# A change to a kernel

A Trainium2 kernel in raw Bass. Each change is traced through the code before it is run; then its result is given, and at the end why.

## The inputs

From the reference program:

~~~python
kernel_name = 'mk_hybrid_d1_jaxref_r4_0144c8'
~~~

The reference program's inputs, by name, type and shape:

~~~text
L0_attn_a_x: float32 [8, 1024, 256]
L0_attn_a_W_qkv: float32 [768, 256]
L0_attn_a_b_qkv: float32 [768]
L0_attn_a_W_o: float32 [256, 256]
L0_attn_a_b_o: float32 [256]
L0_attn_b_W_qkv: float32 [256, 768]
L0_attn_b_W_out: float32 [256, 256]
L0_attn_b_b_out: float32 [256]
L0_ffn_w_gate: float32 [704, 256]
L0_ffn_w_up: float32 [704, 256]
L0_ffn_w_down: float32 [256, 704]
~~~

## The kernel

This version passes the check below. Parts that the changes do not touch are left out, as marked.

~~~python
from contextlib import ExitStack
import numpy as np
import concourse.bass as bass
from concourse import mybir
F32 = mybir.dt.float32
BF16 = mybir.dt.bfloat16
ALU = mybir.AluOpType
ACT = mybir.ActivationFunctionType
AX = mybir.AxisListType
P = 128
BATCH, T, D = 8, 1024, 256
H, DH = 16, 16
F = 704
BLK = 16
TOK = BATCH * T
NT = TOK // P
DC = D // P
QT = T // P
HQ = 4
NG = H // HQ
NQ = BATCH * NG
EPS = 1e-5
SCALE = DH ** -0.5
NEG = -1e30
WINDOW, STRIDE = 128, 64
F_CHUNKS = [(0, 128), (128, 128), (256, 128), (384, 128), (512, 96), (608, 96)]
# ... lines 27 to 31 left out
UP = float(2 ** 22)
# ... lines 33 to 36 left out
        self.half = pair
# ... lines 38 to 41 left out
        def at(lag):
            t = s - lag
            return Tile(t // 2, t % 2) if 0 <= t < count else None
# ... lines 45 to 52 left out
def need(eng, sem, value):
    if isinstance(value, int) and value <= 0:
        return
    eng.wait_ge(sem, value)
# ... lines 57 to 60 left out
def sums_of(o_dram, b):
    return by_tile(o_dram.rearrange("g (h r) t -> (g h) r t", r=2 * DH)[:, DH, :], b)
class Core:
    def __init__(self, nc, ctx):
        self.nc, self.ctx, self.named = nc, ctx, {}
    def sb(self, name, shape, dt=F32):
        return self.ctx.enter_context(self.nc.sbuf_tensor(name, shape, dt))
    def sem(self, name):
        if name not in self.named:
            self.named[name] = self.ctx.enter_context(self.nc.semaphore(name))
        return self.named[name]
# ... lines 72 to 80 left out
            @block.gpsimd
            def _(pool):
                for first, end in runs:
                    pool.sem_clear(range(first, end))
    def sems(self, name, n=2):
        return [self.sem(f"{name}{i}") for i in range(n)]
def blocks(ap):
# ... lines 88 to 94 stand in the diff
        rows = {"g": WROWS, "u": WROWS, "d": P}
        cols = {"g": 8 * D, "u": 8 * D, "d": 2 * F}
        w, v2, mag, sum_ = ({k: sb(f"{nm}_{k}", [rows[k], cols[k]]) for k in "gud"} for nm in ("w", "wv2", "wm", "ws"))
        amax, s22, rinv = ({k: sb(f"{nm}_{k}", [rows[k], cols[k] // BLK]) for k in "gud"}
                           for nm in ("wa", "wsc", "wr"))
        loaded = {k: core.sem(f"w_loaded_{k}") for k in "gud"}
        consts = core.sem("consts_loaded")
        steps = {k: core.sem(f"w_steps_{k}") for k in "gud"}
        mag_made = core.sem("w_mag_made")
# ... lines 104 to 109 stand in the diff
                for c in range(DC):
                    turns.append((k, a * D + c * P, P, dst[:, c, a * WROWS:(a + 1) * WROWS]))
        for a in range(2):
            for c, (c0, cw) in enumerate(F_CHUNKS):
                turns.append(("d", a * F + c0, cw, wdT[0:cw, c, a * P:(a + 1) * P]))
        with nc.Block() as block:
            @block.sync
            def _(sp):
                for k, src, parts in (("g", w_gate, 8), ("u", w_up, 8), ("d", w_down, 2)):
                    sp.dma_start(w[k][:, :].rearrange("p (a k) -> p a k", a=parts),
                                 src.rearrange("(a p) k -> p a k", p=rows[k])).then_inc(loaded[k], 16)
                for dst, src in const_loads:
                    sp.dma_start(dst, src).then_inc(consts, 16)
                sp.wait_ge(consts, 16 * len(const_loads))
            @block.scalar
            def _(act):
                for i, k in enumerate("gud"):
                    act.wait_ge(steps[k], 4)
                    nc.scalar.activation(mag[k][:, :], v2[k][:, :], ACT.Abs, scale=UP).then_inc(mag_made, 1)
                for i, (k, c0, cw, dst) in enumerate(turns):
                    act.wait_ge(turned, i + 1)
                    src = bank[0:cw, i % 8, 0:rows[k]]
                    nc.scalar.activation(dst, src, ACT.Copy).then_inc(copied, 1)
            def scaled_back(eng, k):
                eng.tensor_tensor(blocks(w[k][:, :]), blocks(v2[k][:, :]), spread(s22[k][:, :]),
# ... lines 135 to 140 stand in the diff
            @block.vector
            def _(dve):
                def scale(k):
                    dve.wait_ge(loaded[k], 16)
                    nc.vector.tensor_reduce(amax[k][:, :], blocks(w[k][:, :]), AX.X, ALU.max,
                                            apply_absolute_value=True).then_inc(steps[k], 1)
                    dve.wait_ge(steps[k], 1)
                    nc.vector.tensor_scalar(s22[k][:, :], amax[k][:, :], UP / 6.0, 1e-12 * UP, ALU.mult,
# ... lines 149 to 152 left out
                    nc.vector.scalar_tensor_tensor(blocks(v2[k][:, :]), blocks(w[k][:, :]), TIE_DOWN,
                                                   spread(rinv[k][:, :]), ALU.mult, ALU.mult).then_inc(steps[k], 1)
                def round_to_grid(k):
                    dve.wait_ge(mag_made, "gud".index(k) + 1)
                    nc.vector.scalar_tensor_tensor(sum_[k][:, :], mag[k][:, :], 1.0, v2[k][:, :], ALU.max,
                                                   ALU.add).then_inc(steps[k], 1)
                    dve.wait_ge(steps[k], 5)
                    nc.vector.scalar_tensor_tensor(v2[k][:, :], mag[k][:, :], 1.0, sum_[k][:, :], ALU.max,
                                                   ALU.subtract, reverse1=True).then_inc(steps[k], 1)
                scale("g")
                scale("u")
                round_to_grid("g")
                scale("d")
                round_to_grid("u")
# ... lines 167 to 172 stand in the diff
                for i, (k, c0, cw, dst) in enumerate(turns):
                    pe.wait_ge(quantised[k], 1)
                    if i >= 8:
                        pe.wait_ge(copied, i - 7)
                    r = rows[k]
                    nc.tensor.transpose(bank[0:cw, i % 8, 0:r], w[k][:, c0:c0 + cw],
                                        ident[0:r, 0:r]).then_inc(turned, 1)
def project_stage(nc, core, bank, name, x_dram, w_sb, bias_sb, rope_dram, ident, parts_dram, v_dram):
    NU, W = TOK // (2 * P), 2 * P
    rope = rope_dram is not None
    with ExitStack() as mem:
        def sb(nm, shape, dt=F32):
            return [mem.enter_context(nc.sbuf_tensor(f"{name}_{nm}{i}", shape, dt)) for i in range(2)]
        xin, xn = sb("xin", [P, 2, D]), sb("xn", [P, 2, D])
        st, mv = sb("st", [P, 2, 6]), sb("mv", [P, 2, 2])
        var, rstd = sb("var", [P, 2]), sb("rstd", [P, 2])
        half = sb("mhalf", [P, 2])[0]
        xT = sb("xT", [P, DC, 2, P])
        qk, vs = sb("qk", [P, 2, 2 * D]), sb("vs", [P, 2, D])
        part = [sb(f"part{j}_", [P, 4, W], BF16) for j in range(3)]
        rest = sb("rest", [P, 4, W])
        if rope:
            tab = sb("tab", [P, 2, 2 * DH])
            straight, rot = sb("straight", [P, 2, 2 * D]), sb("rot", [P, 2, 2 * D])
        ps_xT = bank[:, 0, :].rearrange("p (c a t) -> p c a t", c=DC, a=2)
        ps_qk = bank[:, 1:3, :]
        ps_v = bank[:, 3, :].rearrange("p (a n) -> p a n", a=2)
        ps_qkT = bank[:, 4:6, :].rearrange("p b (c a t) -> p (b c) a t", c=2, a=2)
        s = {k: core.sem(f"{name[0]}_{k}") for k in (
# ... lines 202 to 204 left out
        x_loaded, tab_loaded = core.sems(f"{name[0]}_x_loaded"), core.sems(f"{name[0]}_tab_loaded")
        v_stored = core.sems(f"{name[0]}_v_stored")
        part_stored = [core.sems(f"{name[0]}_part{j}_stored") for j in range(3)]
        LOAD, NORM, TURN, MUL, TURN_QK, CUT, STORE = range(7)
# ... lines 209 to 214 left out
        with nc.Block() as block:
            @block.sync
            def _(sp):
                def step(at):
                    if (k := at(LOAD)):
                        need(sp, s["xn_ready"], k.t - 1)
                        sp.dma_start(xin[k.p][:, :, :], x_v[k.t]).then_inc(x_loaded[k.p], 16)
# ... lines 222 to 237 left out
            def _(pool):
                nc.gpsimd.memset(half[:, :], -0.5).then_inc(s["const_ready"], 1)
                pool.wait_ge(s["const_ready"], 1)
                def step(at):
                    if rope and (k := at(TURN_QK)):
                        pool.wait_ge(s["qk_taken"], k.t + 1)
                        need(pool, s["qkT_turned"], k.t - 1)
                        nc.gpsimd.tensor_tensor(qk[k.p][:, :, :], straight[k.p][:, :, :], rot[k.p][:, :, :],
                                                ALU.add).then_inc(s["qk_ready"], 1)
                    if (k := at(NORM)):
                        pool.wait_ge(s["var_ready"], k.t + 1)
                        nc.gpsimd.tensor_tensor(rstd[k.p][:, :], var[k.p][:, :], half[:, :],
                                                ALU.pow).then_inc(s["rstd_ready"], 1)
                    if (k := at(CUT)):
                        pool.wait_ge(s["part1_ready"], k.t + 1)
                        need(pool, part_stored[2][k.p], k.half * 16)
                        nc.gpsimd.tensor_tensor(part[2][k.p][:, :, :], rest[k.p][:, :, :], part[1][k.p][:, :, :],
                                                ALU.subtract).then_inc(s["part2_ready"], 1)
                pipeline(pool, NU, STORE, step)
            @block.vector
            def _(dve):
                def take_qk(m):
                    dve.wait_ge(s["qk_done"], m.t + 1)
                    if not rope:
                        need(dve, s["qkT_turned"], m.t - 1)
                        nc.vector.tensor_tensor(
                            qk[m.p][:, :, :], ps_qk, bias_sb[:, 0:2 * D].unsqueeze(1).to_broadcast([P, 2, 2 * D]),
                            ALU.add).then_inc(s["qk_ready"], 1)
                        return
                    dve.wait_ge(tab_loaded[m.p], (m.half + 1) * 16)
# ... lines 268 to 276 left out
                    nc.vector.tensor_tensor(
                        straight[m.p][:, :, :].rearrange("p a (h d) -> p a h d", d=DH),
                        ps_qk.rearrange("p a (h d) -> p a h d", d=DH),
                        head_wide(tab[m.p][:, :, 0:DH], DH), ALU.mult).then_inc(s["qk_taken"], 1)
                def step(at):
                    if (k := at(NORM)):
                        dve.wait_ge(x_loaded[k.p], (k.half + 1) * 16)
                        for a in range(2):
                            nc.vector.bn_stats(st[k.p][:, a, :], xin[k.p][:, a, :]).then_inc(s["stats_steps"], 1)
                    if (c := at(CUT)):
# ... lines 287 to 290 left out
                        nc.vector.tensor_tensor(rest[c.p][:, :, :], ps_qkT.rearrange("p c a t -> p c (a t)"),
                                                part[0][c.p][:, :, :], ALU.subtract).then_inc(s["rest_ready"], 1)
                    if k:
                        if not c:
                            dve.wait_ge(s["stats_steps"], k.t * 4 + 2)
                        for a in range(2):
                            nc.vector.bn_aggr(mv[k.p][:, a, :], st[k.p][:, a, :]).then_inc(s["stats_steps"], 1)
                        dve.wait_ge(s["stats_steps"], k.t * 4 + 4)
                        need(dve, s["rstd_ready"], k.t - 1)
                        nc.vector.tensor_scalar(var[k.p][:, :], mv[k.p][:, :, 1], EPS, None,
                                                ALU.add).then_inc(s["var_ready"], 1)
                        dve.wait_ge(s["rstd_ready"], k.t + 1)
# ... lines 303 to 306 left out
                        ins.then_inc(s["xn_ready"], 1)
                    if (m := at(MUL)):
                        take_qk(m)
                    if m and not rope:
                        dve.wait_ge(s["v_done"], m.t + 1)
                        need(dve, v_stored[m.p], m.half * 16)
                        nc.vector.tensor_tensor(
                            vs[m.p][:, :, :], ps_v, bias_sb[:, 2 * D:3 * D].unsqueeze(1).to_broadcast([P, 2, D]),
                            ALU.add).then_inc(s["v_ready"], 1)
# ... lines 316 to 339 left out
            def _(pe):
                def step(at):
                    if (k := at(TURN)):
                        pe.wait_ge(s["xn_ready"], k.t + 1)
# ... lines 344 to 396 left out
BANKS = 3
PROBS = 4
# ... lines 399 to 405 left out
        for n, (h, st) in enumerate(zip(heads, streams)):
# ... lines 407 to 433 left out
        after = [("exp", i - BANKS)] if i >= BANKS else ["rows"]
# ... lines 435 to 441 left out
def attend_stage(nc, core, bank, name, parts_dram, v_dram, o_dram, rden_dram, ident, ident_b, mask):
    with ExitStack() as mem:
        def sb(nm, shape, dt=F32, n=2):
            return [mem.enter_context(nc.sbuf_tensor(f"{name}_{nm}{i}", shape, dt)) for i in range(n)]
# ... lines 446 to 453 left out
        left = sb("left", [HQ * QT, P])[0]
        s = {k: core.sem(f"{name[0]}_{k}") for k in (
# ... lines 456 to 478 left out
        with nc.Block() as block:
            @block.sync
            def _(sp):
# ... lines 482 to 508 left out
                def invert_sums():
                    for q in range(2):
                        sp.wait_ge(o_stored[q], 16 * (BATCH - 1) * NG // 2)
                    for b in range(BATCH - 1):
                        sp.dma_start(den[:, b, :], sums_of(o_dram, b)).then_inc(s["den_loaded"], 16)
                    for b in range(BATCH - 1):
                        sp.wait_ge(s["rden_ready"], b + 1)
                        sp.dma_start(by_tile(rden_dram, b), den[:, b, :]).then_inc(s["rden_stored"], 16)
# ... lines 517 to 529 left out
                sp.wait_ge(s["rden_stored"], 16 * (BATCH - 1))
# ... lines 531 to 554 left out
            def _(dve):
                def maxima(b, g):
                    n, p = b * NG + g, g % 2
                    for i, (heads, q, k0, kw, second) in enumerate(MAX_UNITS):
                        src = ps_m[i % BANKS][:, 0:len(heads) * kw].rearrange("p (h k) -> p h k", k=kw)
                        dst = (nmax2[p][:, heads[0]:heads[-1] + 1, q - 4] if second
                               else nmax[p][:, heads[0]:heads[-1] + 1, q])
                        dve.wait_ge(s["max_scores"], upto(b, g, N_MAX, i + 1))
                        nc.vector.tensor_reduce(dst, src, AX.X, ALU.max, negate=True).then_inc(s["max_taken"], 1)
# ... lines 564 to 567 left out
                    src = ps_m[i % BANKS][0:HQ * QT, 0:P]
# ... lines 569 to 572 left out
                    nc.vector.tensor_copy(r[:, 0, :], src).then_inc(s["rows_steps"], 1)
                    dve.wait_ge(s["rows_steps"], n * 2 + 1)
                    nc.vector.tensor_tensor(left[:, :], src, r[:, 0, :], ALU.subtract).then_inc(s["max_taken"], 1)
                    dve.wait_ge(s["max_taken"], upto(b, g, N_MAX, N_MAX))
                    nc.vector.tensor_copy(r[:, 1, :], left[:, :]).then_inc(s["rows_steps"], 1)
                    dve.wait_ge(s["rows_steps"], n * 2 + 2)
                    nc.vector.tensor_tensor(r[:, 2, :], left[:, :], r[:, 1, :],
                                            ALU.subtract).then_inc(s["rows_ready"], 1)
                maxima(0, 0)
                batches(dve, lambda b, g, more: maxima(*following(b, g)) if more else None)
                dve.wait_ge(s["den_loaded"], 16 * (BATCH - 1))
                for b in range(BATCH - 1):
                    nc.vector.reciprocal(den[:, b, :], den[:, b, :]).then_inc(s["rden_ready"], 1)
            @block.scalar
            def _(act):
                def group(b, g, more):
                    n = b * NG + g
                    for i, (k, c, heads, q0, w) in enumerate(EXP_UNITS):
# ... lines 591 to 593 left out
                        src = ps_e[i % BANKS][:, 0:len(heads) * w].rearrange("p (h t) -> p h t", t=w)
                        dst = prob[k % PROBS][:, heads[0]:heads[-1] + 1, q0:q0 + w]
# ... lines 596 to 681 left out
FAR = NGLOB - 4
# ... lines 683 to 699 left out
        after = [("exp", i - 2)] if i > 1 else ["rows"]
# ... lines 701 to 709 left out
def attend_sparse_stage(nc, core, bank, name, parts_dram, v_dram, o_dram, rden_dram, ident, ident_b,
                        masks_dram, own_dram):
    with ExitStack() as mem:
        def sb(nm, shape, dt=F32, n=2):
            return [mem.enter_context(nc.sbuf_tensor(f"{name}_{nm}{i}", shape, dt)) for i in range(n)]
# ... lines 715 to 730 left out
        left = sb("left", [HQ * QT, P], n=1)[0]
        mask = {k: sb(f"mask_{k}", [P, w], BF16, n=1)[0] for k, w in MASK_WIDTHS.items()}
        s = {k: core.sem(f"{name[0]}_{k}") for k in (
# ... lines 734 to 777 left out
        with nc.Block() as block:
            @block.sync
            def _(sp):
# ... lines 781 to 819 left out
                def invert_sums():
                    for q in range(2):
                        sp.wait_ge(o_stored[q], 16 * (BATCH - 1) * NG // 2)
                    for b in range(BATCH - 1):
                        sp.dma_start(den[:, b, :], sums_of(o_dram, b)).then_inc(s["den_loaded"], 16)
                    for b in range(BATCH - 1):
                        sp.wait_ge(s["rden_ready"], b + 1)
                        sp.dma_start(by_tile(rden_dram, b), den[:, b, :]).then_inc(s["rden_stored"], 16)
# ... lines 828 to 840 left out
                sp.wait_ge(s["rden_stored"], 16 * (BATCH - 1))
# ... lines 842 to 844 left out
            def _(pool):
# ... lines 846 to 854 left out
                def make_vd(b, g):
# ... lines 856 to 859 left out
                    nc.gpsimd.tensor_tensor(vd[g % 2][:, :, :], vt[g % 2][:, :, :].rearrange("p d h -> p h d"),
                                            own[:, :, :], ALU.mult).then_inc(s["vd_made"], 1)
# ... lines 862 to 884 left out
            def _(dve):
                def maxima(b, g, i):
                    n, p, unit = b * NG + g, g % 2, NEAR_MAX[i]
                    dve.wait_ge(s["max_scores"], n * NB_MAX + i + 1)
                    if unit:
                        heads, q, k0, kw = unit
                        src = ps_m[i % 2][:, 0:2 * kw].rearrange("p (h k) -> p h k", k=kw)
                        dst = nmax[p][:, heads[0]:heads[-1] + 1, q]
                    else:
                        src = ps_m[i % 2][:, 0:HQ * (QT - 2) * FAR].rearrange("p (h q k) -> p h q k", h=HQ, k=FAR)
                        dst = nfar[p][:, :, :]
                    nc.vector.tensor_reduce(dst, src, AX.X, ALU.max, negate=True).then_inc(s["max_taken"], 1)
# ... lines 897 to 900 left out
                def cut_rows(b, g, _):
                    n, p, i = b * NG + g, g % 2, NB_MAX - 1
                    src = ps_m[i % 2][0:HQ * QT, 0:P]
# ... lines 904 to 907 left out
                    nc.vector.tensor_copy(r[:, 0, :], src).then_inc(s["rows_steps"], 1)
                    dve.wait_ge(s["rows_steps"], n * 2 + 1)
                    nc.vector.tensor_tensor(left[:, :], src, r[:, 0, :], ALU.subtract).then_inc(s["max_taken"], 1)
                    dve.wait_ge(s["max_taken"], n * NB_MAX + NB_MAX)
                    nc.vector.tensor_copy(r[:, 1, :], left[:, :]).then_inc(s["rows_steps"], 1)
                    dve.wait_ge(s["rows_steps"], n * 2 + 2)
                    nc.vector.tensor_tensor(r[:, 2, :], left[:, :], r[:, 1, :],
                                            ALU.subtract).then_inc(s["rows_ready"], 1)
                def global_maxima(b, g, _):
# ... lines 917 to 920 left out
                    nc.vector.tensor_scalar(gneg[p][:, :], gmax[p][:, :], SCALE, None,
                                            ALU.mult).then_inc(s["g_max"], 1)
# ... lines 923 to 929 left out
                dve.wait_ge(s["den_loaded"], 16 * (BATCH - 1))
                for b in range(BATCH - 1):
                    nc.vector.reciprocal(den[:, b, :], den[:, b, :]).then_inc(s["rden_ready"], 1)
            @block.scalar
            def _(act):
                def exp_unit(b, g, i):
# ... lines 936 to 943 left out
                    if w:
                        src = ps_e[i % 2][:, 0:2 * w[0]].rearrange("p (h t) -> p h t", h=2)
                        dst = prob[k % PROBS][:, h:h + 2, 0:w[0]]
                    else:
                        src, dst = ps_e[i % 2], pfar[g % 2][:, h * 4 * P:(h + 1) * 4 * P]
                    nc.scalar.activation(dst, src, ACT.Exp, scale=SCALE).then_inc(s["exp_done"], 1)
                def global_exp(b, g, _):
                    act.wait_ge(s["g_max"], b * NG + g + 1)
                    nc.scalar.activation(pg[:, :], ps_g, ACT.Exp, bias=gneg[g % 2][:, :],
                                         scale=SCALE).then_inc(s["g_exp"], 1)
                def global_copy(b, g, _):
                    act.wait_ge(s["g_turned"], b * NG + g + 1)
                    for c in range(2):
                        half = slice(c * QT // 2, (c + 1) * QT // 2)
# ... lines 958 to 972 left out
            def _(pe):
# ... lines 974 to 995 left out
                def turn_max(b, g, _):
# ... lines 997 to 999 left out
                    nc.tensor.transpose(ps_m[i % 2][0:HQ * QT, 0:P], nmax[g % 2][:, :, :].rearrange("p h q -> p (h q)"),
                                        ident[:, :]).then_inc(s["max_scores"], 1)
# ... lines 1002 to 1076 left out
def sparse_masks():
# ... lines 1078 to 1083 left out
    seen = {
        "own": np.tile(c <= a, 2),
        "near": np.tile(np.hstack([(c > a) | (c % STRIDE == 0), c <= a]), 2),
        "far": np.tile(far_key < 2 * (far_tile - 1), (P, 1)),
        "glob": t <= every32,
        "keys": (every32 % STRIDE == 0) & ((key_tile < t // P - 1) | ((key_tile == t // P - 1) & (key_in <= t % P))),
    }
    assert all(seen[k].shape == (P, w) for k, w in MASK_WIDTHS.items())
# ... lines 1092 to 1109 stand in the diff
        hq, hT = sb("hq", [P, F]), sb("hT", [P, len(F_CHUNKS), P])
        q = {}
        for kind, n in (("x", D), ("h", F)):
            for nm, w in (("v2", n), ("mag", n), ("sum", n), ("amax", n // BLK), ("s22", n // BLK),
                          ("rinv", n // BLK)):
                q[kind, nm] = sb(f"{kind}_{nm}", [P, w], n=1)[0]
        ps_t, ps_y = bank[:, 0, :], bank[:, 1, 0:D]
# ... lines 1117 to 1132 stand in the diff
        def tiled(d):
            return d.rearrange("(t p) d -> t p d", p=P)
        with nc.Block() as block:
            @block.sync
            def _(sp):
                sp.dma_start(den[:, :], sums_of(o_dram, BATCH - 1)).then_inc(s["den_loaded"], 16)
                def step(at):
                    if (k := at(LOAD)):
                        if isinstance(k.t, int) and k.t == 3:
                            sp.wait_ge(s["rden_ready"], 1)
                            sp.dma_start(by_tile(rden_dram, BATCH - 1), den[:, :]).then_inc(s["rden_stored"], 16)
                        if isinstance(k.t, int) and k.t == 7:
                            sp.wait_ge(s["rden_stored"], 16)
                        need(sp, s["on_ready"], k.t - 1)
                        for c in range(DC):
                            heads = slice(c * H // DC, (c + 1) * H // DC)
# ... lines 1149 to 1155 stand in the diff
                        sp.dma_start(tiled(x1_dram)[k.t], x1[k.p][:, :]).then_inc(x1_stored[k.p], 16)
                    if (k := at(X1_LOAD)):
                        sp.wait_ge(x1_stored[k.p], (k.half + 1) * 16)
                        need(sp, s["x2_ready"], k.t - 1)
                        sp.dma_start(x1_back[k.p][:, :], tiled(x1_dram)[k.t]).then_inc(x1_loaded[k.p], 16)
                    if (k := at(STORE)):
                        sp.wait_ge(s["x2_ready"], k.t + 1)
                        sp.dma_start(tiled(out_dram)[k.t], x2[k.p][:, :]).then_inc(x2_stored[k.p], 16)
                pipeline(sp, NT, STORE, step)
# ... lines 1165 to 1167 left out
            def _(pool):
                nc.gpsimd.memset(mhalf[:, :], -0.5).then_inc(s["const_ready"], 1)
                pool.wait_ge(s["const_ready"], 1)
                def scaled_back(kind, dst, k):
                    pool.wait_ge(s[f"{kind}_scaled"], k.t * 2 + 2)
                    need(pool, s[f"{kind}q_turned"], k.t - 1)
                    nc.gpsimd.tensor_tensor(blocks(dst), blocks(q[kind, "v2"][:, :]), spread(q[kind, "s22"][:, :]),
                                            ALU.mult).then_inc(s[f"{kind}q_ready"], 1)
# ... lines 1176 to 1186 stand in the diff
                                                ALU.pow).then_inc(s["rstd_ready"], 1)
                    if (k := at(QUANT_H)):
                        scaled_back("h", hq[k.p][:, :], k)
                pipeline(pool, NT, STORE, step)
            @block.vector
# ... lines 1192 to 1198 stand in the diff
                    dve.wait_ge(s[f"{kind}_steps"], t * 4 + 1)
                    need(dve, s[f"{kind}q_ready"], t)
                    nc.vector.tensor_scalar(b(kind, "s22"), b(kind, "amax"), UP / 6.0, 1e-12 * UP, ALU.mult,
                                            ALU.max).then_inc(s[f"{kind}_steps"], 1)
                def block_rinv(kind, t):
                    dve.wait_ge(s[f"{kind}_steps"], t * 4 + 2)
                    nc.vector.reciprocal(b(kind, "rinv"), b(kind, "s22")).then_inc(s[f"{kind}_steps"], 1)
                def block_value(kind, src, t):
                    dve.wait_ge(s[f"{kind}_steps"], t * 4 + 3)
                    nc.vector.scalar_tensor_tensor(blocks(b(kind, "v2")), blocks(src), TIE_DOWN,
                                                   spread(b(kind, "rinv")), ALU.mult,
                                                   ALU.mult).then_inc(s[f"{kind}_scaled"], 1)
                def round_up(kind, t):
                    dve.wait_ge(s[f"{kind}_mag"], t + 1)
                    nc.vector.scalar_tensor_tensor(b(kind, "sum"), b(kind, "mag"), 1.0, b(kind, "v2"), ALU.max,
                                                   ALU.add).then_inc(s[f"{kind}_steps"], 1)
                def round_off(kind, t):
                    dve.wait_ge(s[f"{kind}_steps"], t * 4 + 4)
                    nc.vector.scalar_tensor_tensor(b(kind, "v2"), b(kind, "mag"), 1.0, b(kind, "sum"), ALU.max,
                                                   ALU.subtract, reverse1=True).then_inc(s[f"{kind}_scaled"], 1)
                def step(at):
# ... lines 1220 to 1226 stand in the diff
                        need(dve, x2_stored[y.p], y.half * 16)
                        nc.vector.tensor_tensor(x2[y.p][:, :], ps_y, x1_back[y.p][:, :],
                                                ALU.add).then_inc(s["x2_ready"], 1)
                    if hh:
                        dve.wait_ge(s["silu_ready"], hh.t + 1)
                        dve.wait_ge(s["up_done"], hh.t + 1)
# ... lines 1233 to 1238 stand in the diff
                        dve.wait_ge(o_loaded[o.p], (o.half + 1) * 16 * 2 * DC)
                        need(dve, s["proj_done"], o.t - 1)
                        nc.vector.tensor_tensor(onT[o.p][:, :, :], onum[o.p][:, :, :], rden[o.p][:, :, :],
# ... lines 1242 to 1286 stand in the diff
                def step(at):
                    if (k := at(UP_)):
                        act.wait_ge(s["gate_done"], k.t + 1)
# ... lines 1290 to 1314 stand in the diff
                def wide(out, w, k):
                    for b in range(2):
                        for c in range(DC):
                            ins = nc.tensor.matmul(out[:, b, :], xqT[k.p][:, c, :],
                                                   w[:, c, b * F // 2:(b + 1) * F // 2],
                                                   start=(c == 0), stop=(c == DC - 1))
                    return ins
                def step(at):
                    if (k := at(UP_)):
                        pe.wait_ge(s["xq_copied"], k.t + 1)
                        need(pe, s["silu_ready"], k.t)
                        wide(ps_g, wgT, k).then_inc(s["gate_done"], 1)
                    if (k := at(PROJ)):
                        pe.wait_ge(s["on_ready"], k.t + 1)
# ... lines 1329 to 1336 stand in the diff
                        need(pe, s["h_ready"], k.t)
                        wide(ps_u, wuT, k).then_inc(s["up_done"], 1)
                    if (k := at(TURN_X)):
                        pe.wait_ge(s["xq_ready"], k.t + 1)
                        need(pe, s["xq_copied"], k.t)
                        for c in range(DC):
                            ins = nc.tensor.transpose(ps_t[:, c * P:(c + 1) * P], xq[k.p][:, c * P:(c + 1) * P],
                                                      ident[:, :])
                        ins.then_inc(s["xq_turned"], 1)
                    if (k := at(TURN_H)):
                        pe.wait_ge(s["hq_ready"], k.t + 1)
                        need(pe, s["hq_copied"], k.t * 2)
                        for c, (c0, cw) in enumerate(F_CHUNKS):
                            ins = nc.tensor.transpose(ps_h[0:cw, c, :], hq[k.p][:, c0:c0 + cw], ident[:, :])
                        ins.then_inc(s["hq_turned"], 1)
                    if (k := at(DOWN)):
                        pe.wait_ge(s["hq_copied"], k.t * 2 + 2)
                        ahead = at(PROJ)
                        if ahead:
                            pe.wait_ge(s["x1_ready"], ahead.t + 1)
                        else:
                            need(pe, s["x2_ready"], k.t)
                        for c, (c0, cw) in enumerate(F_CHUNKS):
                            ins = nc.tensor.matmul(ps_y, hT[k.p][0:cw, c, :], wdT[0:cw, c, :], start=(c == 0),
                                                   stop=(c == len(F_CHUNKS) - 1))
                        ins.then_inc(s["down_done"], 1)
                pipeline(pe, NT, STORE, step)
def build(nc, x, A_w, A_b, A_wo, A_bo, B_w, B_wo, B_bo, w_gate, w_up, w_down, ident_d, identb_d, mask_d,
# ... lines 1365 to 1367 left out
    parts = [dram(f"parts_{l}", (3, 2 * D, TOK), BF16) for l in "AB"]
    v = [dram(f"v_{l}", (TOK, D)) for l in "AB"]
    o = [dram(f"o_{l}", (NG, P, TOK)) for l in "AB"]
    rden = [dram(f"rden_{l}", (H, TOK)) for l in "AB"]
    x1 = [dram(f"x1_{l}", (TOK, D)) for l in "AB"]
    x_mid = dram("x_mid", (TOK, D))
    xf, outf = x.rearrange("b t d -> (b t) d"), out.rearrange("b t d -> (b t) d")
    with ExitStack() as ctx:
        core = Core(nc, ctx)
        bank = ctx.enter_context(nc.psum_tensor("bank", [P, 8, 512], F32))
        ident, ident_b = core.sb("ident", [P, P]), core.sb("ident_b", [P, P], BF16)
        mask_sb = core.sb("mask_sb", [P, P], BF16)
        w_sb, wo_sb, bo_sb = ([core.sb(f"{n}{l}", sh) for l in "AB"]
                              for n, sh in (("w_sb", [P, DC, 3 * D]), ("wo_sb", [P, DC, D]), ("bo_sb", [P, D])))
        b_sb = core.sb("b_sb", [P, 3 * D])
        wgT, wuT = core.sb("wgT", [P, DC, F]), core.sb("wuT", [P, DC, F])
        wdT = core.sb("wdT", [P, len(F_CHUNKS), D])
        loads = [(ident[:, :], ident_d), (ident_b[:, :], identb_d),
                 (mask_sb[:, :], mask_d),
                 (b_sb[:, :], A_b.partition_broadcast(P))]
        for i, (w, wo, bo) in enumerate(((A_w, A_wo, A_bo), (B_w, B_wo, B_bo))):
# ... lines 1389 to 1395 stand in the diff
                core.zero_semaphores()
            project_stage(nc, core, bank, f"p{nm}", src, w_sb[i], b_sb if i == 0 else None,
                          None if i == 0 else rope_d, ident, parts[i], v[i])
            if i == 0:
                attend_stage(nc, core, bank, f"a{nm}", parts[i], v[i], o[i], rden[i], ident, ident_b, mask_sb)
# ... lines 1401 to 1408 stand in the diff
    mask = np.where(seen, 0.0, NEG)
    half = DH // 2
    inv_freq = (1.0 / 10000.0 ** (np.arange(half, dtype=np.float32) / half)).astype(np.float32)
    ang = np.arange(T, dtype=np.float32)[:, None] * inv_freq[None, :]
    cos = np.repeat(np.cos(ang), 2, axis=1)
    sin = np.repeat(np.sin(ang), 2, axis=1) * np.tile([-1.0, 1.0], half)
    rope = np.tile(np.concatenate([cos, sin], axis=1), (BATCH, 1)).astype(np.float32)
    return np.eye(P, dtype=np.float32), mask, rope
def kernel(**inputs):
# ... lines 1418 to 1422 left out
    ident, mask, rope = constants()
    smasks, own = sparse_masks()
    def heads_inside(w):
        qk, v = w[..., :2 * D], w[..., 2 * D:]
        v = v.reshape(v.shape[:-1] + (NG, HQ, DH)).swapaxes(-1, -2).reshape(v.shape)
        return np.ascontiguousarray(np.concatenate([qk, v], axis=-1))
    arrays = {
# ... lines 1430 to 1432 left out
        "w_gate": a["L0_ffn_w_gate"], "w_up": a["L0_ffn_w_up"], "w_down": a["L0_ffn_w_down"],
        "ident_d": ident, "identb_d": ident.astype(ml_dtypes.bfloat16),
# ... lines 1435 to 1443 left out
~~~

## The check

Each version is built for the chip and then run in the instruction-level simulator with its race detector on. The run must end, and the outputs must be finite and agree with the reference within bounds. A version can fail by a data race, a semaphore race, a deadlock, NaN or inf, wrong values, a read of memory that it has not written, or a refusal by the build. The simulator fills memory that was never written with NaN and refuses most reads of bytes that still belong to an earlier tile.

## Change 1, to the kernel above

~~~diff
--- before.py
+++ after.py
@@ -88,7 +88,7 @@
     return ap.rearrange("p (b k) -> p b k", k=BLK)
 def spread(ap):
     return ap.unsqueeze(2).to_broadcast([ap.shape[0], ap.shape[1], BLK])
-def weight_stage(nc, core, bank, const_loads, w_gate, w_up, w_down, ident, wgT, wuT, wdT):
+def weight_stage(nc, core, bank, const_loads, w_gate, w_up, w_down, ident, wgT, wuT, wdT, bo_sb, brow, pick):
     with ExitStack() as mem:
         def sb(name, shape, dt=F32):
             return mem.enter_context(nc.sbuf_tensor(name, shape, dt))
@@ -104,6 +104,10 @@
         quantised = {k: core.sem(f"w_quantised_{k}") for k in "gud"}
         turned = core.sem("w_turned")
         copied = core.sem("w_copied")
+        cleared = core.sem("w_rows_cleared")
+        bias_steps = core.sem("w_bias_steps")
+        whole = [sb(f"bias_bf{j}", [P, D], BF16) for j in range(2)]
+        left = sb("bias_left", [P, D])
         turns = []
         for k, dst in (("g", wgT), ("u", wuT)):
             for a in range(8):
@@ -135,6 +139,13 @@
                                   ALU.mult).then_inc(quantised[k], 1)
             @block.gpsimd
             def _(pool):
+                for row in brow:
+                    nc.gpsimd.memset(row[:, :], 0.0).then_inc(cleared, 1)
+                nc.gpsimd.memset(pick[:, :], 0.0).then_inc(cleared, 1)
+                pool.wait_ge(cleared, 3)
+                for j in range(3):
+                    nc.gpsimd.memset(pick[32 * j:32 * j + 1, :], 1.0).then_inc(cleared, 1)
+                pool.wait_ge(cleared, 6)
                 for k in "gu":
                     pool.wait_ge(steps[k], 6)
                     scaled_back(nc.gpsimd, k)
@@ -167,6 +178,21 @@
                 round_to_grid("d")
                 dve.wait_ge(steps["d"], 6)
                 scaled_back(nc.vector, "d")
+                dve.wait_ge(consts, 16 * len(const_loads))
+                dve.wait_ge(cleared, 6)
+                for l in range(2):
+                    nc.vector.tensor_copy(brow[l][0:1, :], bo_sb[l][0:1, :])
+                    nc.vector.tensor_copy(whole[0][:, :], bo_sb[l][:, :]).then_inc(bias_steps, 1)
+                    dve.wait_ge(bias_steps, l * 4 + 1)
+                    nc.vector.tensor_tensor(left[:, :], bo_sb[l][:, :], whole[0][:, :],
+                                            ALU.subtract).then_inc(bias_steps, 1)
+                    dve.wait_ge(bias_steps, l * 4 + 2)
+                    nc.vector.tensor_copy(brow[l][32:33, :], left[32:33, :])
+                    nc.vector.tensor_copy(whole[1][:, :], left[:, :]).then_inc(bias_steps, 1)
+                    dve.wait_ge(bias_steps, l * 4 + 3)
+                    nc.vector.tensor_tensor(brow[l][64:65, :], left[64:65, :], whole[1][64:65, :],
+                                            ALU.subtract).then_inc(bias_steps, 1)
+                    dve.wait_ge(bias_steps, l * 4 + 4)
             @block.tensor
             def _(pe):
                 pe.wait_ge(consts, 16 * len(const_loads))
@@ -1092,18 +1118,20 @@
     masks = np.where(np.hstack([seen[k] for k in MASK_WIDTHS]), 0.0, NEG)
     own = (r[:, None] // 32 == r[None, :] // 32).astype(np.float32)
     return masks, own
-def feed_stage(nc, core, bank, name, o_dram, rden_dram, x_dram, x1_dram, out_dram, wo_sb, bo_sb, ident, wgT, wuT, wdT):
+def feed_stage(nc, core, bank, name, o_dram, rden_dram, x_dram, x1_dram, out_dram, wo_sb, brow, pick, ident,
+               wgT, wuT, wdT):
     with ExitStack() as mem:
         def sb(nm, shape, dt=F32, n=2):
             return [mem.enter_context(nc.sbuf_tensor(f"{name}_{nm}{i}", shape, dt)) for i in range(n)]
         NBX, NBH = D // BLK, F // BLK
         den = sb("den", [P, P], n=1)[0]
         onum, rden = sb("onum", [P, DC, P]), sb("rden", [P, DC, P])
-        xin, xb, x1, x1_back, x2 = (sb(n, [P, D]) for n in ("xin", "xb", "x1_", "x1b", "x2_"))
+        xin, x1, x1_back, x2 = (sb(n, [P, D]) for n in ("xin", "x1_", "x1b", "x2_"))
         onT = sb("onT", [P, DC, P])
         st, mv, var, rstd = sb("st", [P, 6]), sb("mv", [P, 2]), sb("var", [P, 1]), sb("rstd", [P, 1])
+        shift = sb("shift", [P, 1])
         mhalf = sb("mhalf", [P, 1])[0]
-        xn = sb("xn", [P, D])[0]
+        xn = sb("xn", [P, D])
         xq, xqT = sb("xq", [P, D]), sb("xqT", [P, DC, P])
         gate = sb("gate", [P, F])
         h = sb("h", [P, F])[0]
@@ -1117,16 +1145,16 @@
         ps_g, ps_u = bank[:, 2:4, 0:F // 2], bank[:, 4:6, 0:F // 2]
         ps_h = bank[:, 6:8, :].rearrange("p b (c t) -> p (b c) t", t=P)
         s = {k: core.sem(f"{name[0]}_{k}") for k in (
-            "const_ready", "xb_ready", "den_loaded", "rden_ready", "rden_stored", "on_ready",
-            "proj_done", "x1_ready", "norm_steps", "var_ready", "rstd_ready", "xn_ready",
+            "const_ready", "den_loaded", "rden_ready", "rden_stored", "on_ready",
+            "proj_done", "x1_ready", "norm_steps", "var_ready", "rstd_ready", "shift_ready", "xn_ready",
             "x_steps", "x_scaled", "x_mag", "xq_ready", "xq_turned", "xq_copied", "gate_done", "up_done",
             "silu_ready", "h_ready", "h_steps", "h_scaled", "h_mag", "hq_ready", "hq_turned", "hq_copied",
             "down_done", "x2_ready")}
         o_loaded, x_loaded = core.sems(f"{name[0]}_o_loaded"), core.sems(f"{name[0]}_x_loaded")
         x1_stored, x1_loaded = core.sems(f"{name[0]}_x1_stored"), core.sems(f"{name[0]}_x1_loaded")
         x2_stored = core.sems(f"{name[0]}_x2_stored")
-        LOAD, NORM_O, PROJ, TURN_X, UP_, QUANT_H, TURN_H, DOWN, X2, STORE = range(10)
-        X1_STORE, X1_LOAD = TURN_X, TURN_H
+        LOAD, NORM_O, PROJ, SCALE_X, TURN_X, UP_, QUANT_H, TURN_H, DOWN, X2, STORE = range(11)
+        X1_STORE, X1_LOAD = SCALE_X, TURN_H
         o_h = o_dram.rearrange("g (h r) t -> (g h) r t", r=2 * DH)
         def tokens(k):
             return bass.ds(k.t * P, P)
@@ -1149,7 +1177,7 @@
                             sp.dma_start(onum[k.p][:, c, :], o_h[heads, 0:DH, tokens(k)]).then_inc(o_loaded[k.p], 16)
                             sp.dma_start(rden[k.p][:, c, :], rden_dram[heads, tokens(k)].unsqueeze(1).to_broadcast(
                                 [H // DC, DH, P])).then_inc(o_loaded[k.p], 16)
-                        need(sp, s["xb_ready"], k.t - 1)
+                        need(sp, s["x1_ready"], k.t - 1)
                         sp.dma_start(xin[k.p][:, :], tiled(x_dram)[k.t]).then_inc(x_loaded[k.p], 16)
                     if (k := at(X1_STORE)):
                         sp.wait_ge(s["x1_ready"], k.t + 1)
@@ -1176,11 +1204,6 @@
                 def step(at):
                     if (k := at(TURN_X)):
                         scaled_back("x", xq[k.p][:, :], k)
-                    if (k := at(NORM_O)):
-                        pool.wait_ge(x_loaded[k.p], (k.half + 1) * 16)
-                        need(pool, s["x1_ready"], k.t - 1)
-                        nc.gpsimd.tensor_tensor(xb[k.p][:, :], xin[k.p][:, :], bo_sb[:, :],
-                                                ALU.add).then_inc(s["xb_ready"], 1)
                     if (k := at(PROJ)):
                         pool.wait_ge(s["var_ready"], k.t + 1)
                         nc.gpsimd.tensor_tensor(rstd[k.p][:, :], var[k.p][:, :], mhalf[:, :],
@@ -1192,7 +1215,7 @@
             def _(dve):
                 def b(kind, nm):
                     return q[kind, nm][:, :]
-                def block_amax(kind, src, t):
+                def block_amax(kind, src):
                     nc.vector.tensor_reduce(b(kind, "amax"), blocks(src), AX.X, ALU.max,
                                             apply_absolute_value=True).then_inc(s[f"{kind}_steps"], 1)
                 def block_scale(kind, t):
@@ -1220,7 +1243,7 @@
                     if (k := at(LOAD)) and isinstance(k.t, int) and k.t == 2:
                         dve.wait_ge(s["den_loaded"], 16)
                         nc.vector.reciprocal(den[:, :], den[:, :]).then_inc(s["rden_ready"], 1)
-                    o, x, z, hh, y = at(NORM_O), at(PROJ), at(TURN_X), at(QUANT_H), at(X2)
+                    o, j, x, z, hh, y = at(NORM_O), at(PROJ), at(SCALE_X), at(TURN_X), at(QUANT_H), at(X2)
                     if y:
                         dve.wait_ge(s["down_done"], y.t + 1)
                         dve.wait_ge(x1_loaded[y.p], (y.half + 1) * 16)
@@ -1233,6 +1256,8 @@
                         nc.vector.tensor_tensor(h[:, :].rearrange("p (b n) -> p b n", b=2), ps_u,
                                                 gate[hh.p][:, :].rearrange("p (b n) -> p b n", b=2),
                                                 ALU.mult).then_inc(s["h_ready"], 1)
+                        dve.wait_ge(s["h_ready"], hh.t + 1)
+                        block_amax("h", h[:, :])
                     if z:
                         round_up("x", z.t)
                     if o:
@@ -1242,45 +1267,41 @@
                                                 ALU.mult).then_inc(s["on_ready"], 1)
                     if z:
                         round_off("x", z.t)
-                    if hh:
-                        dve.wait_ge(s["h_ready"], hh.t + 1)
-                        block_amax("h", h[:, :], hh.t)
-                    if x:
-                        dve.wait_ge(s["proj_done"], x.t + 1)
-                        dve.wait_ge(s["xb_ready"], x.t + 1)
-                        need(dve, x1_stored[x.p], x.half * 16)
-                        nc.vector.tensor_tensor(x1[x.p][:, :], ps_y, xb[x.p][:, :],
+                    if j:
+                        dve.wait_ge(s["proj_done"], j.t + 1)
+                        dve.wait_ge(x_loaded[j.p], (j.half + 1) * 16)
+                        need(dve, x1_stored[j.p], j.half * 16)
+                        nc.vector.tensor_tensor(x1[j.p][:, :], ps_y, xin[j.p][:, :],
                                                 ALU.add).then_inc(s["x1_ready"], 1)
+                        dve.wait_ge(s["x1_ready"], j.t + 1)
+                        nc.vector.bn_stats(st[j.p][:, :], x1[j.p][:, :]).then_inc(s["norm_steps"], 1)
+                        dve.wait_ge(s["norm_steps"], j.t * 2 + 1)
                     if hh:
                         block_scale("h", hh.t)
-                    if x:
-                        dve.wait_ge(s["x1_ready"], x.t + 1)
-                        nc.vector.bn_stats(st[x.p][:, :], x1[x.p][:, :]).then_inc(s["norm_steps"], 1)
-                        dve.wait_ge(s["norm_steps"], x.t * 2 + 1)
+                    if j:
+                        nc.vector.bn_aggr(mv[j.p][:, :], st[j.p][:, :]).then_inc(s["norm_steps"], 1)
+                        dve.wait_ge(s["norm_steps"], j.t * 2 + 2)
+                        nc.vector.tensor_scalar(var[j.p][:, :], mv[j.p][:, 1:2], EPS, None,
+                                                ALU.add).then_inc(s["var_ready"], 1)
                     if hh:
                         block_rinv("h", hh.t)
                     if x:
-                        nc.vector.bn_aggr(mv[x.p][:, :], st[x.p][:, :]).then_inc(s["norm_steps"], 1)
-                        dve.wait_ge(s["norm_steps"], x.t * 2 + 2)
-                        nc.vector.tensor_scalar(var[x.p][:, :], mv[x.p][:, 1:2], EPS, None,
-                                                ALU.add).then_inc(s["var_ready"], 1)
+                        dve.wait_ge(s["xn_ready"], x.t + 1)
+                        block_amax("x", xn[x.p][:, :])
                     if hh:
                         block_value("h", h[:, :], hh.t)
                     if x:
-                        dve.wait_ge(s["rstd_ready"], x.t + 1)
-                        nc.vector.tensor_scalar(xn[:, :], x1[x.p][:, :], mv[x.p][:, 0:1], rstd[x.p][:, 0:1],
-                                                ALU.subtract, ALU.mult).then_inc(s["xn_ready"], 1)
-                        dve.wait_ge(s["xn_ready"], x.t + 1)
-                        block_amax("x", xn[:, :], x.t)
+                        block_scale("x", x.t)
+                    if j:
+                        dve.wait_ge(s["rstd_ready"], j.t + 1)
+                        nc.vector.scalar_tensor_tensor(shift[j.p][:, :], mv[j.p][:, 0:1], -1.0, rstd[j.p][:, :],
+                                                       ALU.mult, ALU.mult).then_inc(s["shift_ready"], 1)
+                    if x:
+                        block_rinv("x", x.t)
+                        block_value("x", xn[x.p][:, :], x.t)
                     if hh:
                         round_up("h", hh.t)
-                    if x:
-                        block_scale("x", x.t)
-                    if hh:
                         round_off("h", hh.t)
-                    if x:
-                        block_rinv("x", x.t)
-                        block_value("x", xn[:, :], x.t)
                 pipeline(dve, NT, STORE, step)
             @block.scalar
             def _(act):
@@ -1290,25 +1311,30 @@
                         need(act, s["h_ready"], k.t - 1)
                         nc.scalar.activation(gate[k.p][:, :].rearrange("p (b n) -> p b n", b=2), ps_g,
                                              ACT.Silu).then_inc(s["silu_ready"], 1)
+                    if (k := at(QUANT_H)):
+                        act.wait_ge(s["h_scaled"], k.t * 2 + 1)
+                        nc.scalar.activation(q["h", "mag"][:, :], q["h", "v2"][:, :], ACT.Abs,
+                                             scale=UP).then_inc(s["h_mag"], 1)
+                    if (k := at(PROJ)):
+                        act.wait_ge(s["shift_ready"], k.t + 1)
+                        need(act, s["x_scaled"], k.t * 2 - 3)
+                        nc.scalar.activation(xn[k.p][:, :], x1[k.p][:, :], ACT.Identity, bias=shift[k.p][:, :],
+                                             scale=rstd[k.p][:, :]).then_inc(s["xn_ready"], 1)
                     if (k := at(TURN_X)):
                         act.wait_ge(s["xq_turned"], k.t + 1)
                         need(act, s["up_done"], k.t - 1)
                         nc.scalar.activation(xqT[k.p][:, :, :], ps_t[:, 0:D].rearrange("p (c t) -> p c t", c=DC),
                                              ACT.Copy).then_inc(s["xq_copied"], 1)
-                    if (k := at(QUANT_H)):
-                        act.wait_ge(s["h_scaled"], k.t * 2 + 1)
-                        nc.scalar.activation(q["h", "mag"][:, :], q["h", "v2"][:, :], ACT.Abs,
-                                             scale=UP).then_inc(s["h_mag"], 1)
+                    if (k := at(SCALE_X)):
+                        act.wait_ge(s["x_scaled"], k.t * 2 + 1)
+                        nc.scalar.activation(q["x", "mag"][:, :], q["x", "v2"][:, :], ACT.Abs,
+                                             scale=UP).then_inc(s["x_mag"], 1)
                     if (k := at(TURN_H)):
                         act.wait_ge(s["hq_turned"], k.t + 1)
                         need(act, s["down_done"], k.t - 1)
                         nc.scalar.activation(hT[k.p][:, 0:4, :], ps_h[:, 0:4, :], ACT.Copy).then_inc(s["hq_copied"], 1)
                         nc.scalar.activation(hT[k.p][0:96, 4:6, :], ps_h[0:96, 4:6, :],
                                              ACT.Copy).then_inc(s["hq_copied"], 1)
-                    if (k := at(PROJ)):
-                        act.wait_ge(s["x_scaled"], k.t * 2 + 1)
-                        nc.scalar.activation(q["x", "mag"][:, :], q["x", "v2"][:, :], ACT.Abs,
-                                             scale=UP).then_inc(s["x_mag"], 1)
                 pipeline(act, NT, STORE, step)
             @block.tensor
             def _(pe):
@@ -1329,8 +1355,9 @@
                         need(pe, s["x2_ready"], k.t - (DOWN - PROJ))
                         if isinstance(k.t, int) and k.t <= DOWN - PROJ:
                             need(pe, s["x1_ready"], k.t)
+                        nc.tensor.matmul(ps_y, pick[0:96, :], brow[0:96, :], start=True, stop=False)
                         for c in range(DC):
-                            ins = nc.tensor.matmul(ps_y, onT[k.p][:, c, :], wo_sb[:, c, :], start=(c == 0),
+                            ins = nc.tensor.matmul(ps_y, onT[k.p][:, c, :], wo_sb[:, c, :], start=False,
                                                    stop=(c == DC - 1))
                         ins.then_inc(s["proj_done"], 1)
                     if (k := at(UP_)):
@@ -1389,7 +1416,8 @@
             loads += [(w_sb[i][:, :, :], w.rearrange("(c p) n -> p c n", p=P)),
                       (wo_sb[i][:, :, :], wo.rearrange("(c p) n -> p c n", p=P)),
                       (bo_sb[i][:, :], bo.partition_broadcast(P))]
-        weight_stage(nc, core, bank, loads, w_gate, w_up, w_down, ident, wgT, wuT, wdT)
+        brow, pick = [core.sb(f"bias_row{l}", [P, D], BF16) for l in "AB"], core.sb("bias_pick", [P, P], BF16)
+        weight_stage(nc, core, bank, loads, w_gate, w_up, w_down, ident, wgT, wuT, wdT, bo_sb, brow, pick)
         for i, (src, dst) in enumerate(((xf, x_mid), (x_mid, outf))):
             nm = "AB"[i]
             if i:
@@ -1401,8 +1429,8 @@
             else:
                 attend_sparse_stage(nc, core, bank, f"a{nm}", parts[i], v[i], o[i], rden[i], ident, ident_b,
                                     smasks_d, own_d)
-            feed_stage(nc, core, bank, f"f{nm}", o[i], rden[i], src, x1[i], dst, wo_sb[i], bo_sb[i], ident,
-                       wgT, wuT, wdT)
+            feed_stage(nc, core, bank, f"f{nm}", o[i], rden[i], src, x1[i], dst, wo_sb[i], brow[i], pick,
+                       ident, wgT, wuT, wdT)
 def constants():
     r = np.arange(P)
     seen = r[None, :] <= r[:, None]
~~~

### Trace

1. Hunks in order.
   - `weight_stage` gains `bo_sb, brow, pick`, semaphores `w_rows_cleared` and `w_bias_steps`, two bf16 `whole`, and `left`.
   - Pool memsets `brow` and `pick`. DVE splits the bias into `brow` rows 0, 32 and 64.
   - `feed_stage` drops `xb` and `xb_ready`, adds `shift` and `shift_ready`, and doubles `xn`.
   - Lags become LOAD0 NORM_O1 PROJ2 SCALE_X3 TURN_X4 UP_5 QUANT_H6 TURN_H7 DOWN8 X2 9 STORE10; X1_STORE=3, X1_LOAD=7.
   - SP's `xin` guard becomes `x1_ready`. Pool's bias add goes.
   - DVE is reordered. ACT computes `xn` by Identity.
   - PE opens the `ps_y` group (bank 1) with `pick` × `brow`.
   - `build` allocates and passes the new tensors.

2. Pool clears. Two rows plus `pick` give `cleared` 3, and the wait is 3. Three row memsets at partitions 0, 32, 64 give 6. DVE waits `cleared, 6` and all consts, so no memset overlaps its row writes. SP issues those const loads without waiting for DVE, so no cycle forms.

3. Bias split, l=0: `whole[0]` brings 1, `left` brings 2, `whole[1]` brings 3, the row-64 subtract brings 4; each reader waits the previous value. For l=1 the waits are 5 to 8. Do the two unsignalled copies into rows 0 and 32 matter? Each precedes a signalled DVE instruction whose count is waited, and the Trainium skill's PSUM page calls the VectorE queue strict FIFO. The row-32 copy reads `left`, already waited at 2, and `left` is rewritten only after the wait for 4. PE reads the rows in a later Block. Row 64's inputs and output all start at partition 64, so no quadrant mismatch arises.

4. Values. `bo_sb` is `partition_broadcast`, so rows 0, 32, 64 receive the high, middle and low bf16 parts of the same bias. All other `brow` rows are zero, and `pick` holds ones exactly in those three rows. `pick[0:96,:]` is K=96, M=128 and `brow[0:96,:]` is 96×256, so the output is the bias on all 128 partitions.

5. The accumulate flags. The bias matmul has `start=True` over 128 partitions × 256 columns, and both projection matmuls have `start=False`. By the Trainium skill's PSUM page the first clears the bits and overwrites, and the rest add. Both operands are bf16 in SBUF, the output is fp32 in PSUM: legal. DVE's bf16 outputs are elementwise, not reductions.

6. Space. Weight stage tensors: 4 × 22016 + 4128 = 92192 B, the persistent set about 40 KB, growth 3.3 KB; far from the limit. `feed_stage` shrinks. Persistent growth of 1280 B in the attention stages cannot be totalled, since their allocations are left out.

7. `ps_y` sharing. PROJ of k=s-2 needs `x2_ready` k-6 = s-8, meaning tile s-9, which is the DOWN of step s-1. For k=6 (s=8) no DOWN has run, and `k.t <= DOWN - PROJ` gives `x1_ready` 6. For k=7, `x2_ready` 1 covers DOWN 0. DOWN waits `x1_ready` s-1, the PROJ just issued. In the tail s=66, DOWN 58 needs `x2_ready` 58. Every overwrite follows its reader. The k≤6 test needs s=8 static; the body of `pipeline` is left out, though tiles down to lag 10 exist only from s=10.

8. Can DVE step s=20 stall? It needs `down_done` 12 (tile 11, PE step 19), `silu_ready` and `up_done` 15 (step 19), `x_mag` 17 (tile 16, ACT step 19). For j=18 it needs `proj_done` 19 from PE step 20. Ahead of it sits gate 15, needing `xq_copied` 16 (ACT step 19) and `silu_ready` 15; PROJ needs `on_ready` 19 (DVE step 19) and `x2_ready` 12, signalled earlier in DVE step 20. It proceeds.

9. Rest of DVE step 20. `xn_ready` 18 came from ACT step 19. `block_scale("x",17)` needs `xq_ready` 17, from Pool on tile 16, which waits `x_scaled` 34, raised by `round_off` 16 earlier in this step. `rstd_ready` 19 comes next on Pool from `var_ready` 19, already raised. `round_up("h",14)` needs `h_mag` 15. ACT first does silu 15 (gate 15 done, `h_ready` 14), then Abs on `h_scaled` 29, already raised by `block_value`. No cycle.

10. ACT and PE remainder. ACT PROJ waits `shift_ready` 19 and `x_scaled` 33, both raised. TURN_X 16 needs PE's transpose; PE's up 15 needs `h_ready` 15, raised early by h 14. SCALE_X 17 needs `x_scaled` 35, from `block_value` 17. TURN_H 13 uses Pool's step-19 result. DOWN 12 uses `hq_copied` 26 from ACT step 19. All resolve. At the start, k=0 and 1 skip `k.t * 2 - 3`; the last tile 63 only loses partners.

11. SP. LOAD 20 waits `x1_ready` 19, tile 18, DVE step 20. DVE before that needs X1_LOAD 11 (SP step 18), STORE 9 (step 19), o loads 19 and X1_STORE 16 (step 19). All are earlier.

12. Is `xn[k.p]` rewritten while read? Tile k needs `x_scaled` 2(k-2)+1, exactly `block_value(k-2)`, the last reader. Are `rstd`, `shift` and `x1` rewritten under ACT? For tile j+2 DVE has already waited `xn_ready` j+1 at step j+3, before x1(j+2), var(j+2) and hence Pool's `rstd`. The `x1` store is held by `x1_stored`. This was the riskiest reuse, and it closes at `dve.wait_ge(s["xn_ready"], x.t + 1)`.

13. Single x scratch. `x_steps` runs 4t+1..4t+3 at step t+3, then 4t+4 at step t+4 before amax of t+1. `v2` and `s22` are protected by `need ... q_ready, t`. `mag` of t+1 waits 2t+3, after `round_off` t. `x_scaled` stays value, then off. No wait is met by a foreign increment.

14. Semaphore race on `x1_stored`? X1_LOAD now trails X1_STORE by 4, so tile k+4 shares the semaphore. DVE waits for the store of tile j-2 before writing x1(j), so only one store per semaphore is in flight, and the multiples of 16 stay clean. `xin` reload waits `x1_ready` k-1, its sole reader.

15. Arithmetic. `shift = -mean*rstd`, and xn = rstd·x1 + shift equals (x1-mean)·rstd up to rounding. The bias sum order also moves only rounding. Grid flips near ties stay possible but rare. All `block_amax` calls printed use the two-argument form.

16. Forecast. No ordering, value or legality fault was found. The riskiest access is ACT's read of `x1`, `rstd` and `shift`, closed in step 12. Residual risk is rounding into the quantiser and the unseen `pipeline` body. The version should pass.

Verdict before the run: it passes the check (chance of passing: 86 in 100).

### Result

The version passed the check. It also gave the right result on a Trainium2 chip.

## Why change 1 passed

A near version failed with a data race:

~~~text
RaceCondition: Serialization hazard (Pool instruction with Q7 core 0 writing SBUF partitions 32-47 then Pool instruction with Q7 core 2 writing SBUF partitions 32-47): the earlier instruction is Pool instruction #9 and engine Pool is only synchronized with Pool instructions through #7 when the current instruction issues; two Q7 cores both reading, or both writing, the same 16 SBUF partitions at the same time can corrupt data and hang the Pool engine (seen on trn2 hardware). Make the Pool engine wait for the earlier instruction's completion before it issues the current one.
Earlier instruction:
[cut]
~~~

From that version to this one:

~~~diff
--- before.py
+++ after.py
@@ -146,4 +146,5 @@
                 for j in range(3):
                     nc.gpsimd.memset(pick[32 * j:32 * j + 1, :], 1.0).then_inc(cleared, 1)
+                pool.wait_ge(cleared, 6)
                 for k in "gu":
                     pool.wait_ge(steps[k], 6)
@@ -1276,8 +1277,8 @@
                         nc.vector.bn_stats(st[j.p][:, :], x1[j.p][:, :]).then_inc(s["norm_steps"], 1)
                         dve.wait_ge(s["norm_steps"], j.t * 2 + 1)
-                        nc.vector.bn_aggr(mv[j.p][:, :], st[j.p][:, :]).then_inc(s["norm_steps"], 1)
                     if hh:
                         block_scale("h", hh.t)
                     if j:
+                        nc.vector.bn_aggr(mv[j.p][:, :], st[j.p][:, :]).then_inc(s["norm_steps"], 1)
                         dve.wait_ge(s["norm_steps"], j.t * 2 + 2)
                         nc.vector.tensor_scalar(var[j.p][:, :], mv[j.p][:, 1:2], EPS, None,
~~~

The easiest place to break is on Pool, where the new memsets meet the first scaling. `nc.gpsimd.memset(pick[32 * j:32 * j + 1, :], 1.0)` with j=1 starts at partition 32. The Q7 cores are counted from the operand's start, so core 0 writes in partitions 32-47. `scaled_back(nc.gpsimd, k)` for "g" writes `w[k][:, :]` from partition 0, so core 2 writes the same 16 partitions. The buffers differ, but the rule, which the message states, concerns two cores on the same partitions and not shared bytes.

Without the second `pool.wait_ge(cleared, 6)`, only `pool.wait_ge(cleared, 3)` and `pool.wait_ge(steps[k], 6)` precede the scaling. The latter counts DVE work and says nothing about the three row memsets. The near version's message fits: core 0 then core 2, both writing 32-47, with Pool synchronized through #7 while the earlier instruction is #9. The later instruction is cut off, so "g" scaling is the likely partner. The added wait needs all six memsets complete, which closes the pair. The three row memsets need no wait among themselves, since core 0 writes a different group in each. The first wait, for 3, separates the full-height clears, which start at 0, from the rows at 32 and 64.

The trace in hindsight. The forecast was right. The counts that carry the pass, in steps 7 to 12, recompute correctly. Step 2 covers the deciding lines but tests the memsets only against DVE's row writes. It never asks which Q7 core serves each partition group, or what orders the row memsets before Pool's own "g" scaling. Steps 12 and 16 therefore name the reuse of `x1`, `rstd` and `shift` under ACT as riskiest, and the Pool hazard stays unexamined. Step 7 partly rested on the left-out body of `pipeline`, and step 6 could not total the attention stages. The pass settles both of those doubts, and the rounding doubt of step 15, for these inputs.

To carry over. When Pool instructions with different start partitions are added before other Pool work, map each to its Q7 cores and 16-partition groups, and check that a wait that shows their completion, or a drain, separates any two different cores both reading, or both writing, one group, even where the buffers differ.
